# A change to a kernel

A Trainium2 kernel in raw Bass. Each change is traced through the code before it is run; then its result is given, and at the end why.

## The inputs

From the reference program:

~~~python
kernel_name = 'mk_early_fusion_embed_d1_tok_img256_r4_73974f'
~~~

The reference program's inputs, by name, type and shape:

~~~text
x: float32 [64, 64, 64, 3]
x_txt: int32 [64, 77]
L0_tok_fc0_w: float32 [3, 32]
L0_tok_fc0_b: float32 [32]
L0_tok_ln0_g: float32 [32]
L0_tok_ln0_b: float32 [32]
L0_tok_w1r: float32 [4, 32, 32, 12, 12]
L0_tok_w1i: float32 [4, 32, 32, 12, 12]
L0_tok_w2r: float32 [4, 32, 32, 12, 12]
L0_tok_w2i: float32 [4, 32, 32, 12, 12]
L0_tok_conv_w: float32 [4, 32, 32]
L0_tok_conv_b: float32 [4, 32]
L0_tok_ln_g: float32 [4, 32]
L0_tok_ln_b: float32 [4, 32]
L0_tok_fc1_w: float32 [32, 128]
L0_tok_fc1_b: float32 [128]
L0_tok_fc2_w: float32 [128, 64]
L0_tok_fc2_b: float32 [64]
L0_tok_fc3_w: float32 [64, 1]
L0_tok_fc3_b: float32 [1]
L0_txt_token_emb: float32 [8000, 64]
L0_txt_instr_emb: float32 [1024, 64]
L0_txt_arg_emb: float32 [1024, 64]
L0_txt_gamma: float32 [64]
L0_txt_beta: float32 [64]
L0_attn_W_qkv: float32 [192, 64]
L0_attn_W_proj: float32 [64, 64]
L0_attn_b_proj: float32 [64]
L0_attn_temperature: float32 [1]
L0_ffn_route_id: int32 [64]
L0_ffn_Wi: float32 [128, 64]
L0_ffn_bi: float32 [128]
L0_ffn_Wr: float32 [2, 16, 128, 128]
L0_ffn_br: float32 [2, 16, 128]
L0_ffn_Ws: float32 [2, 1, 128, 128]
L0_ffn_bs: float32 [2, 1, 128]
L0_ffn_Wo: float32 [64, 128]
L0_ffn_bo: float32 [64]
~~~

## The kernel

This version passes the check below. Parts that the changes do not touch are left out, as marked.

~~~python
import numpy as np
import concourse.bass as bass
from concourse import mybir
from contextlib import ExitStack
F32 = mybir.dt.float32
I32 = mybir.dt.int32
ALU = mybir.AluOpType
ACT = mybir.ActivationFunctionType
AX = mybir.AxisListType
IMGS, Y, X, C = 64, 64, 64, 32
PAIRS = IMGS // 2
KX, KYH = 12, 12
KY = 2 * KYH
MODES = KYH * KX
LAYERS = 4
CH = C // 2
STEM = 0
COUPLES = PAIRS // 2
TRIG = 2 * KX
EPS = 1e-5
TXT = 77
TOK = Y + TXT
TH = (TXT + 1) // 2
GATHERS = 8
WCH = MODES // COUPLES
ROWBUFS = 4
def at_least(eng, sem, value):
    if isinstance(value, int) and value <= 0:
        return
    eng.wait_ge(sem, value)
def waits_apart(eng, passed):
    eng.sem_inc(passed, 1)
# ... lines 33 to 36 left out
def each_step(eng, step, drain, per):
    couple(step, 0, per)
    couple(step, 1, per)
    with eng.Fori(2, COUPLES - 1) as i:
# ... lines 41 to 49 left out
def token_network(nc, t, tokens):
    with ExitStack() as ctx:
        def sb(name, shape, dt=F32):
            return ctx.enter_context(nc.sbuf_tensor(name, shape, dt))
        def sem(name):
            return ctx.enter_context(nc.semaphore(name))
        h_dram = nc.dram_tensor("h_scratch", [PAIRS, 128, 16 * 128], F32).ap()
        g_dram = nc.dram_tensor("g_scratch", [KY, 2, IMGS, 2, 6 * CH * 2], F32).ap()
        wsb = sb("wsb", [128, MODES, 2, C])
        xsb = sb("xsb", [128, MODES, IMGS])
        hc = [sb(f"hc{p}", [128, 16, 128]) for p in range(2)]
        ho = [sb(f"ho{h}", [128, 8, 128]) for h in range(2)]
        hp = [sb(f"hp{p}", [128, 2, C, 2, 16]) for p in range(2)]
        zb = [sb(f"zb{p}", [128, 2, 512]) for p in range(2)]
        gin = sb("gin", [128, 4, 2, KX // 2, CH])
        gt = [sb(f"gt{p}", [128, CH, 4, 2, KX // 2]) for p in range(2)]
        asb = [sb(f"asb{p}", [128, 2 * KX, C, 2]) for p in range(2)]
        sq = [sb(f"sq{u}", [128, C + 1, 16]) for u in range(2)]
        sql = [sb(f"sql{u}", [128, 2, C + 1, 8]) for u in range(2)]
        zt = [sb(f"zt{h}", [128, 2, 512]) for h in range(2)]
        var = [sb(f"var{u}", [128, 16]) for u in range(2)]
        rstd = [sb(f"rstd{u}", [128, 16]) for u in range(2)]
# ... lines 72 to 78 stand in the diff
        hst = [wsb[:, 16 * p:16 * p + 16].rearrange("p m s c -> p (m s c)") for p in range(2)]
        ident = sb("ident", [128, 128])
        d1 = sb("d1", [128, 2, 2 * KX, 2])
        cy = sb("cy", [128, KY])
        gbx = sb("gbx", [128, LAYERS, 2, C])
# ... lines 84 to 87 left out
        cw = sb("cw", [128, LAYERS, 2 * C])
        cwm = sb("cwm", [128, LAYERS, 2])
        cwl = sb("cwl", [128, 2 * C])
        cb = sb("cb", [64, LAYERS, C])
        cbm = sb("cbm", [64, LAYERS])
# ... lines 93 to 103 left out
        idx = sb("idx", [128, 3, TH], I32)
        emb = sb("emb", [128, TH, 64])
        txt_gb = sb("txt_gb", [128, 2, 64])
        tstat = sb("tstat", [128, TH])
        tmhalf = sb("tmhalf", [128, TH])
# ... lines 109 to 112 left out
        more = sb("more", [128, TH - 25, 64])
        by_row = lambda flat: flat.rearrange("p (a n) -> p a n", n=64)
        a2_rows = [by_row(tile[:].rearrange("p u n -> p (u n)")) for tile in a2]
        rows1 = [(slice(0, C), by_row(a1[:].rearrange("p y n -> p (y n)"))), (slice(C, TH), a2_rows[0][:, 0:TH - C])]
        rows2 = [(slice(0, 9), a2_rows[0][:, 7:16]), (slice(9, 25), a2_rows[1]), (slice(25, TH), more[:])]
        ps = ctx.enter_context(nc.psum_tensor("ps", [128, 8, 512], F32))
        def is_last(s):
            return isinstance(s, int) and s == LAYERS
        def main_ps(s, h, u):
            return ps[:, u if is_last(s) else 2 * h + u, :]
        t_mid, t_last = ps[:, 4, :], ps[:, 2, :]
        z_mid, z_last = [ps[:, 5 + c, :] for c in range(2)], [ps[:, 6 + c, 0:128] for c in range(2)]
        x_ps = ps[:, 6, 0:2 * MODES]
        a_ps = ps[:, 7, 0:8 * TRIG * 2]
        f1_ps, f2_ps, f3_ps = ps[:, 4:8, :], ps[:, 4:6, :], ps[:, 3, :]
# ... lines 128 to 131 left out
        passed = sem("passed")
# ... lines 133 to 152 left out
        hc_ready = sem("hc_ready")
# ... lines 154 to 159 left out
        zl_psr = sem("zl_psr")
        zl_ready = sem("zl_ready")
        h_out = [sem(f"h_out{h}") for h in range(2)]
        h_in = [[sem(f"h_in{p}{h}") for h in range(2)] for p in range(2)]
# ... lines 164 to 170 stand in the diff
        a1_ready = sem("a1_ready")
        f2_psr = sem("f2_psr")
        a2_ready = sem("a2_ready")
        f3_psr = sem("f3_psr")
# ... lines 175 to 180 left out
        tnorm = sem("tnorm")
        trstd_ready = sem("trstd_ready")
# ... lines 183 to 189 left out
        TNORM = 16
        NCONST = 16 * len(loads)
        NLATE = 16 * len(late_loads)
        def rank(s, g):
            return s * PAIRS + g
# ... lines 195 to 203 stand in the diff
            return tile[0:64 + 2 * TRIG].rearrange("k e (v c r) -> k c (e v) r", v=2, r=8)[:, c:c + n]
        def hp_unit(b, h, u):
            return hp[b][:, u, :, :, 8 * h:8 * h + 8].rearrange("p c v r -> p (c v) r")
        @block.sync
        def _(sp):
# ... lines 209 to 222 left out
            def load_w(s, i):
                if not (isinstance(i, int) and i == 0 and isinstance(s, int) and s == 0):
                    sp.wait_ge(w_cent, s * COUPLES + i)
                    waits_apart(sp, passed)
                sp.dma_start(wsb[:, bass.ds(i * WCH, WCH)], t["w"][bass.ds(s, 1), :, bass.ds(i * WCH, WCH)]
# ... lines 228 to 230 left out
            def store_h(s, g, h):
                sp.wait_ge(hc_ready, 4 * rank(s, g) + 2 * h + 2)
                waits_apart(sp, passed)
# ... lines 234 to 237 left out
            def load_gt(b, g):
                for c in range(2):
                    src = g_dram[:, c, bass.ds(2 * g, 2)].rearrange("k m b n -> k (m b n)")
                    sp.dma_start(gin[64 * c:64 * c + KY].rearrange("k m s a c -> k (m s a c)"), src).then_inc(gt_in[b], 16)
                    for n in range(2):
                        sp.dma_start(gin[64 * c + 32:64 * c + 32 + KY, :, n].rearrange("k m a c -> k m (a c)"),
                                     src.rearrange("k (m s n) -> k m s n", m=4, s=2)[:, :, 1 - n]).then_inc(gt_in[b], 16)
            def stem_step(i, p, h):
                g = 2 * i + p
                if behind(i, p, h, 0, 2):
                    if p == 0 and h == 0:
                        load_w(0, i)
                    if h == 1 and (nxt := behind(i, p, 0, -4, 2)):
                        sp.wait_ge(main_ready, 2 * rank(0, g) + 2)
                        waits_apart(sp, passed)
# ... lines 253 to 256 left out
            def between(s, final):
                for h in range(2):
                    sp.wait_ge(h_out[h], 16 * PAIRS * s)
                waits_apart(sp, passed)
# ... lines 261 to 276 stand in the diff
                waits_apart(sp, passed)
                load_gt(1 if final else 0, 1)
            def layer_pass(s):
                between(s, False)
                def step(i, p, h):
# ... lines 282 to 284 left out
                    if nxt := where(i, p, h, -2):
                        sp.wait_ge(main_ready, 2 * rank(s, g) + h + 1)
                        waits_apart(sp, passed)
                        load_h(0, *nxt)
                    if h == 1 and behind(i, p, h, 0, 2) and (nxt := where(i, p, 0, -4)):
                        sp.wait_ge(gt_ready, rank(s, g) + 1 - PAIRS + 1)
                        waits_apart(sp, passed)
# ... lines 292 to 297 left out
            def last_pass(s):
                between(s, True)
                def step(i, p, h):
                    g = 2 * i + p
                    if behind(i, p, h, 0, 2) and (nxt := where(i, p, h, -4)):
                        if h == 0:
                            sp.wait_ge(gt_ready, rank(s, g) + 1 - PAIRS + 1)
                            waits_apart(sp, passed)
                            load_gt(p, nxt[0])
                        sp.wait_ge(main_ready, 2 * rank(s, g) + h + 1)
                        waits_apart(sp, passed)
                        load_h(p, *nxt)
                    if h == 0 and (c := behind(i, p, 1, 4, 2)):
                        n = 2 * c[0] + c[1]
                        sp.wait_ge(hst_ready, 2 * n + 2)
                        waits_apart(sp, passed)
                        for m in range(2):
                            for k in range(2):
                                for u in range(2):
                                    row = 32 * (2 * k + u)
                                    sp.dma_start(
                                        tokens[bass.ds(2 * n + m, 1)].rearrange("a y x -> (a y) x")[0:Y]
                                        .rearrange("(e k u v) x -> k u v e x", k=2, u=2, v=2)[k, u],
                                        hst[c[1]][row:row + 2].rearrange("v (e m x) -> v m e x", m=2, x=64)[:, m]
                                        ).then_inc(tok_out[c[1]], 16)
                    if isinstance(i, int) and i == COUPLES - 1 and p == 0 and h == 0:
                        sp.wait_ge(tnorm, TNORM)
                        sp.dma_start(tokens[:, Y:Y + TH, :], emb[0:64]).then_inc(txt_out, 16)
                        sp.dma_start(tokens[:, Y + TH:TOK, :], emb[64:128, 0:TXT - TH]).then_inc(txt_out, 16)
                each_step(sp, step, 2, 2)
            with sp.Fori(1, LAYERS) as s:
                layer_pass(s)
            last_pass(LAYERS)
# ... lines 331 to 334 left out
        def _(pe):
            pe.wait_ge(const_in, NCONST)
            pe.wait_ge(consts_ready, CONSTS)
            def widen_stem(p, i, h):
                q = 2 * (2 * i + p) + h
                at_least(pe, norm_ready, 2 * q - 2)
# ... lines 341 to 347 left out
            def widen(s, b, g, h):
                q = 2 * rank(s, g) + h
                pe.wait_ge(norm_ready, 2 * q if is_last(s) else 2 * q - 2)
                if h == 0:
                    if is_last(s):
                        pe.wait_ge(zl_ready, 8 * g + 8)
                    else:
                        for c in range(2):
                            pe.wait_ge(zb_ready[c], rank(s, g) - PAIRS + 1)
# ... lines 357 to 360 left out
            def conv(s, b, g, h):
                if is_last(s):
                    pe.wait_ge(h_in[b][h], 16 * ((LAYERS - 1) * PAIRS * (1 - b) + (g - b) // 2 + 1) if isinstance(g, int)
                               else loaded_last(b, g))
                else:
                    pe.wait_ge(h_in[b][h], 16 * (rank(s, g) - PAIRS + 1))
                if isinstance(g, int) and g == 0 and h == 0:
                    pe.wait_ge(cw_ready, s)
                waits_apart(pe, passed)
                for r in range(8):
                    for u in range(2):
                        for m in range(2):
                            k = slice(64 * u, 64 * u + 64)
                            last = nc.tensor.matmul(main_ps(s, h, u)[64 * m:64 * m + 64, r:512:8],
                                                    hc[b][k, 8 * h + r, 64 * m:64 * m + 64], cwl[k],
                                                    start=False, stop=True, skip_group_check=True,
                                                    tile_position=(64 * u, 64 * m))
# ... lines 378 to 386 left out
            def i1(s, g, first, end):
                if first == 0:
                    pe.wait_ge(gt_ready, rank(s, g) - PAIRS + 1)
                    pe.wait_ge(x_ready, PAIRS * s if isinstance(g, int) and g < 3 else rank(s, g) - 2)
                    waits_apart(pe, passed)
# ... lines 392 to 395 left out
            def i1_last(b, g, h, e):
                if h == 0 and e == 0:
                    pe.wait_ge(gt_ready, rank(LAYERS, g) - PAIRS + 1)
                if isinstance(g, int):
                    at_least(pe, zl_ready, 8 * g + 4 * h + 2 * e)
                waits_apart(pe, passed)
# ... lines 402 to 415 left out
            def turn_last(g, h, k):
                n = 4 * rank(LAYERS, g) + 2 * h
                pe.wait_ge(norm_ready, n + 2)
                pe.wait_ge(hc_ready, n + k)
# ... lines 420 to 423 left out
            def f1(s, b, g, j):
# ... lines 425 to 429 left out
                for k in range(8):
                    for a in range(2):
                        for u in range(2):
                            row = 64 * a + 32 * u
                            last = nc.tensor.matmul(a_ps[row:row + 32, 2 * TRIG * k:2 * TRIG * k + 2 * TRIG],
                                                    hp[b][:, u, 8 * j + k].rearrange("p v r -> p (v r)"),
                                                    d1[:, a].rearrange("p x s -> p (x s)"),
                                                    start=True, stop=True, tile_position=(0, row))
                last.then_inc(a_psr, 1)
            def f2(s, b, g, m):
                if m == 0:
                    pe.wait_ge(a_ready, 4 * rank(s, g) + 4)
                    at_least(pe, x_ready, rank(s, g))
                for a in range(6):
                    for c in range(2):
                        o = KY * (6 * m + a)
                        last = nc.tensor.matmul(x_ps[64 * c:64 * c + 64, o:o + KY],
                                                asb[b][:, KX * m + 2 * a + c].rearrange("y c s -> y (c s)"),
                                                cy[:], start=True, stop=True, tile_position=(0, 64 * c))
# ... lines 449 to 466 left out
            def layer(s):
                def pair(g):
                    return None if isinstance(g, int) and not 0 <= g < PAIRS else g
# ... lines 470 to 495 left out
                    step(g)
                with pe.Fori(3, PAIRS - 1) as g:
                    step(g)
# ... lines 499 to 521 stand in the diff
                at_least(pe, a2_ready, n)
                pe.wait_ge(zl_ready, batches_before(g, h, k))
                for y in range(4):
                    rows = slice(32 * y, 32 * y + 32)
                    last = nc.tensor.matmul(f1_ps[:, y, :], fc1[rows],
                                            ho[h][rows, 4 * k:4 * k + 4, :].rearrange("c a n -> c (a n)"),
                                            start=True, stop=True, tile_position=(32 * y, 0))
                last.then_inc(f1_psr, 1)
            def batches_before(g, h, k):
                n = 8 * g + 4 * h + 2 * k + 16
                return min(n, 8 * PAIRS) if isinstance(n, int) else n
            def fc2_rows(g, h, k):
                n = 4 * g + 2 * h + k
                for u in range(2):
                    pe.wait_ge(a1_ready, 2 * n + u + 1)
                    for v in range(2):
                        last = nc.tensor.matmul(f2_ps[64 * v:64 * v + 64, u, :], fc2[:], a1[:, 2 * u + v, :],
                                                start=True, stop=True, tile_position=(0, 64 * v))
                last.then_inc(f2_psr, 1)
            def fc3_rows(g, h):
                pe.wait_ge(a2_ready, 4 * g + 2 * h + 2)
                at_least(pe, hst_ready, 2 * g + h)
                for k in range(2):
                    for u in range(2):
                        row = 32 * (2 * k + u)
                        last = nc.tensor.matmul(f3_ps[row:row + 32], fc3[:], a2[k][:, u, :],
                                                start=True, stop=True, tile_position=(0, row))
                last.then_inc(f3_psr, 1)
            def loaded_last(b, g):
                return 8 * (g - b) + 16 + 16 * (LAYERS - 1) * PAIRS * (1 - b)
# ... lines 552 to 575 left out
            with pe.Fori(1, LAYERS) as s:
                mix(s)
                i1(s, 0, 0, 16)
                layer(s)
            mix(LAYERS)
# ... lines 581 to 586 left out
        def _(act):
# ... lines 588 to 599 left out
            def gelu(s, g, h, u):
# ... lines 601 to 604 left out
                act.wait_ge(zt_ready, 4 * (rank(s, g) - PAIRS) + 2 * h + u + 1)
                nc.scalar.activation(hp_unit(0, h, u), zt[h][:, u].rearrange("p (n r) -> p n r", r=8), ACT.Gelu
                                     ).then_inc(hp_ready, 1)
            def hc_copy(s, g, h, k):
                if k == 0:
                    at_least(act, h_out[h], 16 * rank(s, g))
                act.wait_ge(t_ready, 4 * rank(s, g) + 2 * h + k + 1)
                dst = ho[h][:, 4 * k:4 * k + 4].rearrange("p a n -> p (a n)")
                if s is STEM:
                    nc.scalar.activation(dst, t_mid, ACT.Identity, bias=stem_gb[:, 1:2], scale=stem_gb[:, 0:1]).then_inc(hc_ready, 1)
                else:
                    nc.scalar.copy(dst, t_mid).then_inc(hc_ready, 1)
# ... lines 617 to 619 left out
            def affine(g, h, k):
                act.wait_ge(t_ready, 4 * rank(LAYERS, g) + 2 * h + k + 1)
                nc.scalar.activation(ho[h][:, 4 * k:4 * k + 4].rearrange("p a n -> p (a n)"), t_last, ACT.Identity,
                                     bias=lnp[:, 1:2], scale=lnp[:, 0:1]).then_inc(hc_ready, 1)
            def a_copy(s, b, g, j):
                act.wait_ge(a_psr, 4 * rank(s, g) + j + 1)
                nc.scalar.copy(asb[b][:, :, 8 * j:8 * j + 8, :].rearrange("p x g s -> p g x s"),
                               a_ps.rearrange("p (g x s) -> p g x s", g=8, s=2)).then_inc(a_ready, 1)
            def z_copy(s, g):
                act.wait_ge(z_psr, rank(s, g) - PAIRS + 1)
                nc.scalar.copy(z_part(zb[0], CH, CH), z_mid[1][0:64 + 2 * TRIG].rearrange("k (c e n) -> k c e n", c=CH, e=2)
                               ).then_inc(zb_ready[1], 1)
            def x_copy(s, g):
                act.wait_ge(x_psr, rank(s, g) + 1)
                dst, src = xsb[:, :, bass.ds(2 * g, 2)], x_ps.rearrange("p (m k) -> p k m", m=2)
                if s is STEM:
                    nc.scalar.activation(dst, src, ACT.Copy, scale=stem_gb[:, 2:3]).then_inc(x_ready, 1)
                else:
                    nc.scalar.copy(dst, src).then_inc(x_ready, 1)
            def coefficients(s, g, n):
                if n == 0:
                    act.wait_ge(gt_in[0], 96 * (rank(s, g) - PAIRS + 1))
                dst, src = gt[0][:, :, :, n, :], gin[:, :, n].rearrange("k m a c -> k c m a")
                if n == 0:
                    nc.scalar.copy(dst, src)
                else:
                    nc.scalar.activation(dst, src, ACT.Copy, scale=side[:]).then_inc(gt_ready, 1)
            def stem():
                def step(i, p, h):
# ... lines 649 to 654 left out
                    if t:
                        hc_copy(STEM, *t, 0)
# ... lines 657 to 662 left out
                    if t:
                        hc_copy(STEM, *t, 1)
                each_step(act, step, 3, 2)
            def layer(s):
                def even(i, p):
                    here, old, older, nxt = (where(i, p, 0, lag) for lag in (0, 2, 4, -2))
                    if older:
                        hc_copy(s, older[0], 1, 0)
                    if here:
                        square(s, here[0], 0, 0)
                    if older:
                        hc_copy(s, older[0], 1, 1)
                    if here:
                        square(s, here[0], 0, 1)
                    if old:
                        gelu(s, old[0], 1, 0)
                        hc_copy(s, old[0], 0, 0)
                    if here and nxt:
# ... lines 681 to 691 stand in the diff
                        square(s, here[0], 1, 0)
                        square(s, here[0], 1, 1)
                    if old:
                        for j in range(4):
# ... lines 696 to 707 stand in the diff
            def gelu1(g, h, k):
                act.wait_ge(f1_psr, 4 * g + 2 * h + k + 1)
                for u in range(2):
                    nc.scalar.activation(a1[:, 2 * u:2 * u + 2, :], f1_ps[:, 2 * u:2 * u + 2, :], ACT.Gelu, bias=fc1b[:]
                                         ).then_inc(a1_ready, 1)
            def gelu2(g, h, k):
                act.wait_ge(f2_psr, 4 * g + 2 * h + k + 1)
                at_least(act, f3_psr, 2 * g + h)
# ... lines 716 to 730 left out
                        affine(*c, 1)
                each_step(act, step, 2, 2)
            stem()
            act.sem_inc(hp_ready, 4 * PAIRS)
# ... lines 735 to 745 stand in the diff
        @block.vector
        def _(dve):
            def text_rows():
                n = 0
                def link(*ins):
# ... lines 751 to 756 left out
                link(*[v.memset(tile, 0.0) for tile in (*add, *top)], v.memset(idx[:], 0), v.memset(tmhalf[:], -0.5))
                dve.wait_ge(txt_in, 48)
                link(v.tensor_scalar(add[0][:, PAD + 1:], state[:, 0:TXT - 1], 5.0, None, ALU.is_equal))
                link(v.tensor_tensor(top[0][:, PAD:], add[0][:, PAD:], pos, ALU.mult))
                b = 0
                for d in (1, 2, 4, 8, 16, 32, 64):
                    link(v.tensor_tensor(add[1 - b][:, PAD:], add[b][:, PAD:], add[b][:, PAD - d:PAD - d + TXT], ALU.add),
                         v.tensor_tensor(top[1 - b][:, PAD:], top[b][:, PAD:], top[b][:, PAD - d:PAD - d + TXT], ALU.max))
                    b = 1 - b
                link(v.tensor_tensor(args, pos, top[b][:, PAD:], ALU.subtract))
                for half in range(2):
# ... lines 768 to 787 stand in the diff
            def text_end(n):
                v, wide = nc.vector, [128, TH, 64]
                if n == 0:
                    dve.wait_ge(trstd_ready, 1)
                    v.tensor_tensor(emb[:], emb[:], tstat[:].unsqueeze(2).to_broadcast(wide), ALU.mult).then_inc(tnorm, 1)
                if n == 1:
                    dve.wait_ge(tnorm, TNORM - 2)
                    v.tensor_tensor(emb[:], emb[:], txt_gb[:, 0:1, :].to_broadcast(wide), ALU.mult).then_inc(tnorm, 1)
                if n == 2:
                    dve.wait_ge(tnorm, TNORM - 1)
                    v.tensor_tensor(emb[:], emb[:], txt_gb[:, 1:2, :].to_broadcast(wide), ALU.add).then_inc(tnorm, 1)
# ... lines 799 to 801 left out
            small = [(cb[:], cbm[:], [64, LAYERS, C]),
                     (cw[:, 0:LAYERS - 1].rearrange("p l (c v) -> p l v c", v=2), cwm[:, 0:LAYERS - 1], [128, LAYERS - 1, 2, C]),
                     (cw[:, LAYERS - 1].rearrange("p (v c) -> p v c", v=2), cwm[:, LAYERS - 1], [128, 2, C]),
# ... lines 805 to 819 left out
            nc.vector.memset(ps[:, 5:7, :], 0.0).then_inc(consts_ready, 1)
# ... lines 821 to 823 left out
            def reduce(s, g, h, u):
                n = 4 * rank(s, g) + 2 * h + u
                dve.wait_ge(sq_ready, n + 1)
                if s is STEM:
                    at_least(dve, root_ready, 2 * g + h - 1)
                    dst, src = sums[h][:, u], sq[u][:].rearrange("p c n -> p n c")
                    nc.vector.tensor_reduce(dst, src, axis=AX.X, op=ALU.add).then_inc(var_ready, 1)
                    return
                at_least(dve, rstd_ready, n - 1)
                if is_last(s):
                    dst, src = var[u][:].rearrange("p (v r) -> p v r", v=2), sql[u][:].rearrange("p v c r -> p v r c")
                else:
                    dst, src = var[u][:], sq[u][:].rearrange("p c n -> p n c")
                nc.vector.tensor_reduce(dst, src, axis=AX.X, op=ALU.add).then_inc(var_ready, 1)
            def normalise(s, g, h, u):
# ... lines 839 to 844 left out
                else:
                    at_least(dve, hp_ready, n - 3)
# ... lines 847 to 881 left out
            def z_copy(s, g):
                dve.wait_ge(z_psr, rank(s, g) - PAIRS + 1)
                nc.vector.tensor_copy(z_part(zb[0], 0, CH), z_mid[0][0:64 + 2 * TRIG].rearrange("k (c e n) -> k c e n", c=CH, e=2)
                                      ).then_inc(zb_ready[0], 1)
            def z_copy_last(b, g, h, e):
                dve.wait_ge(zl_psr, 4 * g + 2 * h + e + 1)
                for c in range(2):
                    nc.vector.tensor_copy(z_part_last(zb[b], CH * c + 8 * h + 4 * e, 4),
                                          z_last[c][0:64 + 2 * TRIG].rearrange("k (c n r) -> k c n r", c=4, r=8)
                                          ).then_inc(zl_ready, 1)
            def coefficients(b, g):
                dve.wait_ge(gt_in[b], 48 * (g - b) + 96 + 96 * (LAYERS - 1) * PAIRS * (1 - b))
                for n in range(2):
                    dst, src = gt[b][:, :, :, n, :], gin[:, :, n].rearrange("k m a c -> k c m a")
                    if n == 0:
                        nc.vector.tensor_copy(dst, src)
                    else:
                        nc.vector.tensor_scalar(dst, src, side[:], None, ALU.mult).then_inc(gt_ready, 1)
            def w_sum(s, i):
# ... lines 901 to 903 left out
                nc.vector.tensor_reduce(wmean[:], wsb[:, bass.ds(i * WCH, WCH)],
                                        axis=AX.X, op=ALU.add).then_inc(w_mean, 1)
            def stem():
                def step(i, p, h):
# ... lines 908 to 914 left out
                    if here:
                        for u in range(2):
                            reduce(STEM, g, h, u)
# ... lines 918 to 925 left out
            def layer(s):
                def even(i, p):
# ... lines 928 to 934 left out
                    if here:
                        reduce(s, *here, 0)
                    if old:
                        bias(s, *old, 1)
                    if here:
                        reduce(s, *here, 1)
                def odd(i, p):
                    here, old = where(i, p, 1, 0), where(i, p, 1, 1)
                    if old:
                        normalise(s, *old, 0)
                        gain(s, *old, 0)
                        bias(s, *old, 0)
                    if here:
# ... lines 948 to 959 stand in the diff
                        w_sum(s, i)
                each_step(dve, lambda i, p, h: odd(i, p) if h else even(i, p), 2, 2)
            def last_pass(s):
                def step(i, p, h):
# ... lines 964 to 972 left out
                    if h == 1 and (soon := where(i, p, 0, -4)):
                        coefficients(p, soon[0])
                    if behind(i, p, h, 0, 2):
                        reduce(s, 2 * i + p, h, 0)
                    if nxt:
                        z_copy_last(1 - p, *nxt, 1)
                    if behind(i, p, h, 0, 2):
                        reduce(s, 2 * i + p, h, 1)
# ... lines 981 to 985 left out
            def out_copy(g, h, b):
                dve.wait_ge(f3_psr, 2 * g + h + 1)
                if h == 0:
# ... lines 989 to 1017 stand in the diff
                    z_copy_last(0, 0, h, e)
            coefficients(1, 1)
            last_pass(LAYERS)
        @block.gpsimd
        def _(pool):
# ... lines 1023 to 1025 left out
            def rstds(s, g, h, u):
                pool.wait_ge(var_ready, 4 * rank(s, g) + 2 * h + u + 1)
                nc.gpsimd.tensor_tensor(rstd[u][:], var[u][:], mhalf[:], ALU.pow).then_inc(rstd_ready, 1)
            def w_centre(s, i):
                k = COUPLES * s + i
                chunk = wsb[:, bass.ds(i * WCH, WCH)]
# ... lines 1032 to 1034 left out
                waits_apart(pool, passed)
# ... lines 1036 to 1040 left out
                waits_apart(pool, passed)
# ... lines 1042 to 1051 left out
            def stem():
                for i in range(COUPLES):
                    w_centre(STEM, i)
                    if i == 1:
                        pool.wait_ge(idx_ready, 6)
                    if i > 0:
                        gather(GATHERS * (i - 1), min(GATHERS, 3 * TH - GATHERS * (i - 1)))
                pool.wait_ge(tnorm, TNORM - 3)
                nc.gpsimd.tensor_tensor(tstat[:], tstat[:], tmhalf[:], ALU.pow).then_inc(trstd_ready, 1)
            def gather(first, count):
                for k, c in [divmod(n, TH) for n in range(first, first + count)]:
                    dst = emb[:, c, :] if k == 0 else [tile[:, c - at.start, :] for at, tile in (rows1, rows2)[k - 1]
                                                       if at.start <= c < at.stop][0]
                    nc.gpsimd.indirect_dma_start(
                        out=dst, out_offset=None, in_=t[("token_emb", "instr_emb", "arg_emb")[k]],
                        in_offset=bass.IndirectOffsetOnAxis(ap=idx[:, k, c:c + 1], axis=0)).then_inc(gathered, 16)
            stem()
            pool.sem_inc(rstd_ready, 4 * PAIRS)
            with pool.Fori(1, LAYERS) as s:
                run_pass(s)
            run_pass(LAYERS, final=True)
BLK = TOK // 3
KEYS = 119
KEY0 = [0, 11, 22]
HEADS, HD = 8, 8
HID, EXPERTS = 128, 16
QPAD = 160
assert 3 * BLK == TOK and KEY0[2] + KEYS == TOK
def attention_and_experts(nc, t, tokens, out):
    with ExitStack() as ctx:
        def sb(name, shape, dt=F32):
            return ctx.enter_context(nc.sbuf_tensor(name, shape, dt))
        def sem(name):
            return ctx.enter_context(nc.semaphore(name))
# ... lines 1086 to 1131 left out
        route = sb("route", [1, IMGS], I32)
        ps = ctx.enter_context(nc.psum_tensor("pst", [128, 8, 512], F32))
        s_ps = ps[:, 0:2, 0:4 * KEYS]
        p_ps = ps[0:KEYS, 2:4, :]
        o_ps = ps[:, 4, 0:3 * HEADS * (HD + 1)]
        fr_ps = [ps[:, 5, :], ps[:, 6, :]]
# ... lines 1138 to 1195 left out
        def _(sp):
# ... lines 1197 to 1208 left out
            def step(i, p, b):
                if b == 0 and at(i, p, 0, 0):
                    if not (isinstance(i, int) and i == 0):
                        sp.wait_ge(h1_ready, num(i, p) - 1)
                        waits_apart(sp, t_passed)
                    load(xr[p], i, p, xr_in[p])
                if b == 0 and at(i, p, 0, 0) and (c := at(i, p, 0, -6)):
                    sp.wait_ge(xn_ready, num(i, p) + 1)
                    waits_apart(sp, t_passed)
                    load(xs[p], c[0], c[1], xs_in[p])
                if b == 2 and (c := at(i, p, 0, 6)):
                    sp.wait_ge(fin_ready, num(c[0], c[1]) + 1)
                    waits_apart(sp, t_passed)
# ... lines 1222 to 1228 left out
        def _(pe):
# ... lines 1230 to 1232 left out
            def front1(i, p):
# ... lines 1234 to 1236 left out
                waits_apart(pe, t_passed)
# ... lines 1238 to 1254 left out
            def scores(i, p, b):
# ... lines 1256 to 1260 left out
                waits_apart(pe, t_passed)
# ... lines 1262 to 1289 left out
            def back_o(i, p):
                g = num(i, p)
                pe.wait_ge(osb_ready, g + 1)
                pe.wait_ge(q_ready, min(g + 3, PAIRS) if isinstance(g, int) else g + 3)
                waits_apart(pe, t_passed)
# ... lines 1295 to 1302 left out
            def back_y(i, p):
# ... lines 1304 to 1306 left out
                waits_apart(pe, t_passed)
# ... lines 1308 to 1365 left out
        def _(act):
# ... lines 1367 to 1375 left out
            def qk_copy(i, p):
# ... lines 1377 to 1379 left out
                nc.scalar.copy(kT[:].rearrange("d m n -> d (m n)"), fr_ps[1][:, 0:2 * TOK]).then_inc(k_ready, 1)
# ... lines 1381 to 1391 left out
            def pT_copy(i, p, b):
# ... lines 1393 to 1395 left out
                nc.scalar.copy(pT[:].rearrange("k h n -> k (h n)"), p_ps.rearrange("k a n -> k (a n)")).then_inc(pT_ready, 1)
            def oT_copy(i, p):
                act.wait_ge(oT_psr, num(i, p) + 1)
                nc.scalar.copy(oT[0:64].rearrange("d b n -> d (b n)"), fr_ps[0][0:64, 0:384]).then_inc(oT_ready, 1)
            def yT_copy(i, p):
                act.wait_ge(yT_psr, num(i, p) + 1)
                nc.scalar.copy(yT[0:64].rearrange("d b n -> d (b n)"), ff_ps[0:64, 0:384]).then_inc(yT_ready, 1)
# ... lines 1403 to 1441 left out
        def _(dve):
# ... lines 1443 to 1455 left out
            def norm(x, n, sq, st, mu, va, chain, base, va_ready, g, free):
                wide = [128, 3, 64]
# ... lines 1458 to 1462 left out
                nc.vector.tensor_tensor(n[:], x[:], mu[:].unsqueeze(2).to_broadcast(wide), ALU.subtract).then_inc(chain, 1)
# ... lines 1464 to 1552 left out
        def _(pool):
            pool.wait_ge(t_setup, 6)
            def power(va, rs, va_ready, rs_ready, i, p):
                g = num(i, p)
                pool.wait_ge(va_ready, g + 1)
                waits_apart(pool, t_passed)
                nc.gpsimd.tensor_scalar(va[:], va[:], 1.0 / 64, EPS, ALU.mult, ALU.add).then_inc(rs_ready, 1)
                pool.wait_ge(rs_ready, 2 * g + 1)
                nc.gpsimd.tensor_tensor(rs[:], va[:], mh[:], ALU.pow).then_inc(rs_ready, 1)
            def keys(i, p, m):
# ... lines 1563 to 1566 left out
                wide = [128, HEADS // 2, TOK]
# ... lines 1568 to 1702 left out
~~~

## The check

Each version is built for the chip and then run in the instruction-level simulator with its race detector on. The run must end, and the outputs must be finite and agree with the reference within bounds. A version can fail by a data race, a semaphore race, a deadlock, NaN or inf, wrong values, a read of memory that it has not written, or a refusal by the build. The simulator fills memory that was never written with NaN and refuses most reads of bytes that still belong to an earlier tile.

## Change 1, to the kernel above

~~~diff
--- before.py
+++ after.py
@@ -72,7 +72,8 @@
         mhalf = sb("mhalf", [128, 16])
         sums, root, inv, step = ([sb(f"{n}{h}", [128, 2, 16]) for h in range(2)] for n in ("sums", "root", "inv", "step"))
         wmean = sb("wmean", [128, WCH, 2])
-        gs = [sb(f"gs{n}", [2 * IMGS, 2, 2, KX // 2, CH]) for n in range(ROWBUFS)]
+        gs = [flat[:, 768 * n:768 * n + 768].rearrange("p (g b s a c) -> p g b s a c", g=2, b=2, s=2, c=CH)
+              for flat in (hp[1][:].rearrange("p u c v r -> p (u c v r)"), asb[1][:].rearrange("p x c s -> p (x c s)")) for n in range(2)]
         xin = [sb(f"xin{p}", [128, 2, 128]) for p in range(2)]
         a1 = sb("a1", [128, 4, 512])
         a2 = [sb(f"a2{k}", [128, 2, 512]) for k in range(2)]
@@ -164,7 +165,7 @@
         gt_in = [sem(f"gt_in{p}") for p in range(2)]
         mix_ready = sem("mix_ready")
         gs_part = sem("gs_part")
-        gs_ready = sem("gs_ready")
+        gs_ready = [sem(f"gs_ready{b}") for b in range(2)]
         g_out = [sem(f"g_out{n}") for n in range(ROWBUFS)]
         gt_ready = sem("gt_ready")
         f1_psr = sem("f1_psr")
@@ -195,9 +196,10 @@
         def where(i, p, h, lag):
             c = behind(i, p, h, lag, 2)
             return c and (2 * c[0] + c[1], c[2])
-        def stored(eng, s, r):
-            if r >= ROWBUFS:
-                eng.wait_ge(g_out[r % ROWBUFS], 32 * (KY // ROWBUFS * (s - 1) + r // ROWBUFS))
+        def stored(eng, s, e):
+            at_least(eng, g_out[e % ROWBUFS], 32 * (KY // 2 // ROWBUFS * (s - 1) + e // ROWBUFS))
+        def by_group(bank):
+            return bank.rearrange("i (a s g c) -> i g s a c", s=2, g=2, c=CH)
         def z_part(tile, c, n):
             return tile[0:64 + 2 * TRIG].rearrange("k e (c n) -> k c e n", n=16)[:, c:c + n]
         def z_part_last(tile, c, n):
@@ -261,16 +263,16 @@
                 for b in range(2 if final else 1):
                     for h in range(2):
                         load_h(b, b, h)
-                for r in range(KY):
-                    row = (s - 1) * KY + r
-                    sp.wait_ge(gs_ready, row + 1)
+                for e in range(KY // 2):
+                    for b in range(2):
+                        sp.wait_ge(gs_ready[b], KY // 2 * (s - 1) + e + 1)
                     waits_apart(sp, passed)
-                    for b in range(2):
-                        sp.dma_start(g_dram[r, :, :, b, :].rearrange("g i n -> i g n"),
-                                     gs[r % ROWBUFS][64 * b:64 * b + IMGS].rearrange("i g s a c -> i g (s a c)")
-                                     ).then_inc(g_out[r % ROWBUFS], 16)
+                    for j in range(2):
+                        sp.dma_start(g_dram[2 * e + j].rearrange("g i b n -> i g (b n)"),
+                                     gs[e % ROWBUFS][64 * j:64 * j + 64].rearrange("i g b s a c -> i g (b s a c)")
+                                     ).then_inc(g_out[e % ROWBUFS], 16)
                 for n in range(ROWBUFS):
-                    sp.wait_ge(g_out[n], 32 * (KY // ROWBUFS) * s)
+                    sp.wait_ge(g_out[n], 32 * (KY // 2 // ROWBUFS) * s)
                     waits_apart(sp, passed)
                 load_gt(0, 0)
                 sp.wait_ge(gt_ready, (s - 1) * PAIRS + 1)
@@ -499,23 +501,28 @@
                 for g in range(PAIRS - 1, PAIRS + 2):
                     step(g)
             def mix(s):
+                before = KY // 2 * (s - 1)
                 pe.wait_ge(x_ready, PAIRS * s)
                 pe.wait_ge(w_cent, COUPLES * s)
+                pe.wait_ge(hc_ready, 4 * PAIRS * s)
                 waits_apart(pe, passed)
-                for r in range(KY):
-                    row = (s - 1) * KY + r
-                    if r >= ROWBUFS:
-                        pe.wait_ge(gs_ready, row - ROWBUFS + 1)
+                for e in range(KY // 2):
+                    if e >= 4:
+                        for b in range(2):
+                            pe.wait_ge(gs_ready[b], before + e - 3)
                         waits_apart(pe, passed)
                     for a in range(6):
-                        for b in range(2):
-                            k = slice(64 * b, 64 * b + 64)
-                            last = nc.tensor.matmul(
-                                ps[64 * b:64 * b + IMGS, r % ROWBUFS, 64 * a:64 * a + 64],
-                                xsb[k, KY * a + r, :], wsb[k, KY * a + r].rearrange("k s c -> k (s c)"),
-                                start=True, stop=True, tile_position=(64 * b, 64 * b))
+                        for j in range(2):
+                            for b in range(2):
+                                k, mode = slice(64 * b, 64 * b + 64), KY * a + 2 * e + j
+                                last = nc.tensor.matmul(
+                                    ps[64 * j:64 * j + 64, 2 * (e % 4) + b, 64 * a:64 * a + 64],
+                                    xsb[k, mode, :], wsb[k, mode].rearrange("k s c -> k (s c)"),
+                                    start=True, stop=True, tile_position=(64 * b, 64 * j))
                     last.then_inc(mix_ready, 1)
-                pe.wait_ge(gs_ready, KY * s)
+                for b in range(2):
+                    pe.wait_ge(gs_ready[b], KY // 2 * s)
+                waits_apart(pe, passed)
             def fc1_rows(g, h, k):
                 n = 4 * g + 2 * h + k
                 pe.wait_ge(hc_ready, 4 * PAIRS * LAYERS + n + 1)
@@ -681,11 +688,10 @@
                         coefficients(s, nxt[0], 0)
                     if old:
                         gelu(s, old[0], 1, 1)
-                        hc_copy(s, old[0], 0, 1)
+                    if here and nxt:
+                        coefficients(s, nxt[0], 1)
                     if older:
                         x_copy(s, older[0])
-                    if here and nxt:
-                        coefficients(s, nxt[0], 1)
                 def odd(i, p):
                     here, old, nxt = (where(i, p, 0, lag) for lag in (0, 2, -2))
                     if here:
@@ -696,12 +702,19 @@
                             if j == 3 and nxt:
                                 z_copy(s, nxt[0])
                             a_copy(s, 0, old[0], j)
+                            if j == 0:
+                                hc_copy(s, old[0], 0, 1)
                     elif nxt:
                         z_copy(s, nxt[0])
                     if here:
                         gelu(s, here[0], 0, 0)
                         gelu(s, here[0], 0, 1)
                 each_step(act, lambda i, p, h: odd(i, p) if h else even(i, p), 2, 2)
+            def mix(s):
+                for e in range(KY // 2):
+                    stored(act, s, e)
+                    act.wait_ge(mix_ready, KY // 2 * (s - 1) + e + 1)
+                    nc.scalar.copy(gs[e % ROWBUFS][:, :, 1], by_group(ps[:, 2 * (e % 4) + 1, 0:KX * C])).then_inc(gs_ready[1], 1)
             def conv_weights(s):
                 act.wait_ge(main_ready, 2 * PAIRS * s)
                 nc.scalar.copy(cwl[:], cw[:, bass.ds(s - 1, 1)].rearrange("p a n -> p (a n)")).then_inc(cw_ready, 1)
@@ -735,11 +748,13 @@
             act.wait_ge(late_in, NLATE)
             with act.Fori(1, LAYERS) as s:
                 conv_weights(s)
+                mix(s)
                 for c in range(2):
                     coefficients(s, 0, c)
                 z_copy(s, 0)
                 layer(s)
             conv_weights(LAYERS)
+            mix(LAYERS)
             for h in range(2):
                 act.wait_ge(h_out[h], 16 * PAIRS * LAYERS)
             last_pass(LAYERS)
@@ -768,20 +783,24 @@
                     k, r, w = TH * half, slice(64 * half, 64 * half + 64), TH if half == 0 else TXT - TH
                     for m, src in enumerate((state[r, k:k + w], add[b][r, PAD + k:PAD + k + w], args[r, k:k + w])):
                         v.tensor_copy(idx[r, m, 0:w], src).then_inc(idx_ready, 1)
-            def text_norm():
-                v, wide, n = nc.vector, [128, TH, 64], 0
+            def chained(n):
                 def link(*ins):
                     nonlocal n
                     for x in ins:
                         x.then_inc(tnorm, 1)
                     n += len(ins)
                     dve.wait_ge(tnorm, n)
+                return link
+            def text_sum():
+                v, wide, link = nc.vector, [128, TH, 64], chained(0)
                 dve.wait_ge(gathered, 16 * 3 * TH)
                 for rows in (rows1, rows2):
                     link(*[v.tensor_tensor(emb[:, piece], emb[:, piece], tile, ALU.add) for piece, tile in rows])
                 link(v.tensor_reduce(tstat[:], emb[:], axis=AX.X, op=ALU.add))
                 link(v.tensor_scalar(tstat[:], tstat[:], 1.0 / 64, None, ALU.mult))
                 link(v.tensor_tensor(emb[:], emb[:], tstat[:].unsqueeze(2).to_broadcast(wide), ALU.subtract))
+            def text_squares():
+                v, link = nc.vector, chained(TNORM - 8)
                 link(*[v.tensor_tensor(tile, emb[:, piece], emb[:, piece], ALU.mult) for piece, tile in rows1])
                 link(*[v.tensor_reduce(tstat[:, piece], tile, axis=AX.X, op=ALU.add) for piece, tile in rows1])
                 link(v.tensor_scalar(tstat[:], tstat[:], 1.0 / 64, EPS, ALU.mult, ALU.add))
@@ -948,12 +967,11 @@
                         reduce(s, *here, 0)
                     if old:
                         normalise(s, *old, 1)
-                    if here:
-                        reduce(s, *here, 1)
-                    if old:
                         gain(s, *old, 1)
                     if nxt := where(i, p, 0, -2):
                         z_copy(s, nxt[0])
+                    if here:
+                        reduce(s, *here, 1)
                     if old:
                         bias(s, *old, 1)
                     if here and p == 0:
@@ -989,29 +1007,29 @@
                     at_least(dve, tok_out[b], 64 * (g - b))
                 nc.vector.tensor_scalar(hst[b][:, 512 * h:512 * h + 512], f3_ps, fc3b[:], None, ALU.add).then_inc(hst_ready, 1)
             def mix(s):
-                for r in range(KY):
-                    stored(dve, s, r)
-                    dve.wait_ge(mix_ready, (s - 1) * KY + r + 1)
-                    copy = nc.vector.tensor_copy(gs[r % ROWBUFS][:].rearrange("i g s a c -> i g s a c"),
-                                                 ps[:, r % ROWBUFS, 0:KX * C].rearrange("i (a s g c) -> i g s a c", s=2, g=2, c=CH))
-                    if r == 0:
+                for e in range(KY // 2):
+                    stored(dve, s, e)
+                    dve.wait_ge(mix_ready, KY // 2 * (s - 1) + e + 1)
+                    copy = nc.vector.tensor_copy(gs[e % ROWBUFS][:, :, 0], by_group(ps[:, 2 * (e % 4), 0:KX * C]))
+                    if e == 0:
                         copy.then_inc(gs_part, 1)
                         dve.wait_ge(gs_part, s)
-                        dc = gs[0][0:IMGS, :, 0, 0, :]
+                        dc = gs[0][0:IMGS, :, 0, 0, 0, :]
                         copy = nc.vector.tensor_tensor(dc, dc, cb[:, bass.ds(s - 1, 1), :]
                                                        .rearrange("p a (g c) -> p (a g) c", g=2), ALU.add)
-                    copy.then_inc(gs_ready, 1)
+                    copy.then_inc(gs_ready[0], 1)
             stem()
             dve.wait_ge(x_ready, PAIRS)
             nc.vector.tensor_scalar(xsb[:, 0, :], xsb[:, 0, :], stem_gb[:, 3:4], None, ALU.add).then_inc(dc_ready, 1)
             dve.sem_inc(gain_ready, 4 * PAIRS)
-            text_norm()
             dve.wait_ge(late_in, NLATE)
+            mix(1)
+            text_sum()
             with dve.Fori(1, LAYERS) as s:
-                mix(s)
                 z_copy(s, 0)
                 layer(s)
-            mix(LAYERS)
+                mix(s + 1)
+            text_squares()
             coefficients(0, 0)
             for h in range(2):
                 for e in range(2):
~~~

### Trace

1. The hunks in order.
- Tiles: `gs` loses its own SBUF and becomes four 768-float views, two in `hp[1]` and two in `asb[1]`.
- Semaphores: `gs_ready` becomes a pair, one per bank half `b`.
- Helpers: `stored` counts 12 steps per layer instead of 24; `by_group` is new.
- SP `between`: 12 steps of two DMAs, each from one partition half of `gs`.
- PE `mix`: two modes per step, all eight PSUM banks, a new wait on `hc_ready`.
- ACT `layer`: `hc_copy(.., 0, 1)` moves after `a_copy` j=0, and `coefficients(.., 1)` moves ahead of `x_copy`. ACT gains `mix`, called before each layer and before the last pass.
- DVE text: `text_norm` is split into `text_sum` and `text_squares` on `tnorm`.
- DVE `odd`: `reduce(.., 1)` moves after `gain` and `z_copy`.
- DVE `mix`: copies only the b=0 bank. Main order: `mix(1)`, `text_sum()`, then a loop ending in `mix(s + 1)`, then `text_squares()`.

2. Sizes of the views. `hp[1]` holds 2·32·2·16 = 2048 floats per partition and the views use 0..1535. `asb[1]` holds 24·32·2 = 1536 floats, used exactly. One view is g2·b2·s2·a6·c16 = 768. SBUF use shrinks.

3. Are `hp[1]` and `asb[1]` free during a mix? The printed layer code uses `hp_unit(0, h, u)` and `a_copy(s, 0, ...)`, so layers touch index 0. If the stem alternates over both, PE `mix(1)` waits `x_ready` ≥ 32. The last x copy follows f2's reads of `asb`, and f2 waits `a_ready`, which follows f1's reads of `hp`. Both writers of `gs` wait `mix_ready`, so they come after that. Closed for the printed lines by `pe.wait_ge(x_ready, PAIRS * s)`.

4. Mix matmuls. For e=0, a=0 the order is (j0,b0) to bank 0 partitions 0-63, (j0,b1) to bank 1 partitions 0-63, (j1,b0) to bank 0 partitions 64-127, (j1,b1) to bank 1 partitions 64-127. Row tile b always writes its own bank, so the two row tiles never share one. The Trainium skill's PSUM page names sharing as the collision case. For e=3 the banks are 6 and 7; for e=4 they are 0 and 1 again, after both `gs_ready[b]` ≥ before+1. The last step, e=11, takes banks 6 and 7 after before+8, which is e=7's copy. Mode index KY·a+2e+j reaches 120+23 = 143.

5. Banks 4 to 7 are new to the mix. Bank 4 is `t_mid`, and its last reader `hc_copy` is covered by `hc_ready` ≥ 4·32·s: 128 after the stem. `x_ready` covers bank 6 as `x_ps`, and through `a_ready` bank 7. Is the zero fill `nc.vector.memset(ps[:, 5:7, :], 0.0)` destroyed for `z_mid`, which is read on partitions 0..111? The mix leaves finite values in columns 0..383. Bank 6 already received `x_ps` on all 128 partitions in the stem, so one half of z already met nonzero finite leftovers. The deciding table rows and `i1`'s matmul lines are left out; no fault is shown.

6. Copies and stores. `by_group` gives i,g,s,a,c with sizes 2,2,6,16, and `gs[..][:, :, 0]` gives the same. These are four free dims, as in the replaced DVE copy. The new ACT copy has four as well, while the other printed ACT operands have at most three. Is that legal there? The SBUF page of the Trainium skill describes an operand as a 4-D layout beside a channel count, but it does not say that ACTIVATE takes the full form. A residual build risk stays open. The DMA writes `g_dram[2e+j]` as i,g,(b n) = 64,2,384 from 64,2,(2·2·6·16 = 384), which matches.

7. Reuse of `gs`. At s=1, e=4, `stored` waits `g_out[0]` ≥ 32·(0+1) = 32, which is the two DMAs of e=0. At s=2, e=0 it waits 96, and each slot gets 3·32 = 96 per layer. SP waits for both `gs_ready[b]` before a store. For the dc add, the DVE waits `gs_part` ≥ s and only the add increments `gs_ready[0]`, so counts are 12 per layer on both semaphores.

8. Text chain counts. `text_sum` starts at 0: rows1 gives 2, rows2 gives 5, the reduce 6, the scale 7, the subtract 8. `text_squares` starts at `TNORM - 8` = 8: two products give 10, two reduces 12, the tensor_scalar 13. `text_end` supplies the other three, up to 16. The numbers themselves agree.

9. Who waits on the second part? GpSimd's `stem()` ends with `pool.wait_ge(tnorm, TNORM - 3)`, a wait for 13, and no hunk touches it. Only after it come the pow, `pool.sem_inc(rstd_ready, 4 * PAIRS)` and the loop of `run_pass(s)`. Formerly `text_norm()` ran before the DVE layer loop and brought `tnorm` to 13. Now the DVE brings it only to 8 before the loop, and `text_squares()` stands after the loop.

10. Can the DVE reach `text_squares()` without GpSimd? In layer 1 the first reduce is (1,0,0,0), n = 4·32 = 128, with `at_least(dve, rstd_ready, n - 1)`, so 127 is needed. Does the stem raise `rstd_ready`? Its reduce branch uses `root_ready` and returns, and the `sem_inc` of 128 after GpSimd's `stem()` exists to make up the missing counts. The printed increments of `rstd_ready` are that one and `rstds`, both on GpSimd; `rstds` for layers runs in `run_pass`, beyond the blocked wait. The DVE therefore stops at its first reduce in layer 1.

11. Could another path lift `tnorm` from 8 to 13? `text_end(0)` waits `trstd_ready` ≥ 1, which GpSimd raises after the same blocked wait; `text_end(1)` and `text_end(2)` wait 14 and 15. A second cycle exists anyway: `mix(2)` on the DVE needs `mix_ready`, and PE `mix(2)` needs `w_cent` ≥ 32, while the layer weights are centred after GpSimd's stem. No printed line breaks either cycle.

12. The start of the run up to there. `mix(1)` on PE needs `w_cent` ≥ 16, given in GpSimd's stem before the `tnorm` wait. `text_sum` needs all gathers, also issued before it. Both complete. The moved ACT and DVE calls in `layer` matter only later.

13. Weighing. The views, banks and counts of the first mix show no printed race. The four-dim ACT operand is a possible build refusal, unproved. The cycle is certain on every schedule: GpSimd waits for `tnorm` 13 from `text_squares`, which lies behind a DVE loop whose first reduce waits on `rstd_ready` from GpSimd. The forecast is a deadlock in layer 1.

Verdict before the run: it deadlocks (chance of passing: 3 in 100).

### Result

The version deadlocked.

~~~text
DeadlockException: Deadlock detected!
simulate(): machine quiescent with 8 timeline(s) still parked — deadlock:
  Core 0: PL waits for DVE, DVE waits for PL.
  The program has branches, so an instruction said to be still to come may never run.
  Core 0: PL is stuck at I-11244 (TensorTensor, kernel.py:1078): tnorm (Sem165) is 8 and must be >= 13. DVE I-10266 (TensorTensor, kernel.py:804) would add 1, but comes 290 instructions after I-9607, where DVE is stuck; 7 more instructions would add to it.
  Core 0: DVE is stuck at I-9607 (TensorReduce, kernel.py:856): rstd_ready (Sem120) is 0 and must be >= 127. PL I-11245 (EventSemaphore, just after kernel.py:1078) would add 128, but comes 1 instruction after I-11244, where PL is stuck; 64 more instructions would add to it.
  Core 0: ACT is stuck at I-7883 (Activation, kernel.py:605): var_ready (Sem116) is 128 and must be >= 129. DVE I-9607 (TensorReduce, kernel.py:856) would add 1, but DVE is stuck at it; 63 more instructions would add to it.
  Core 0: SP is stuck at I-413 (EventSemaphore, just before kernel.py:238): main_ready (Sem114) is 66 and must be >= 67. PE I-3270 (Matmult, kernel.py:376) adds 1 on each pass of its loop, and PE is stuck in that loop at I-3393; 25 more instructions would add to it.
  Core 0: PE is stuck at I-3393 (EventSemaphore, just before kernel.py:361): norm_ready (Sem121) is 128 and must be >= 130. DVE I-9617 (TensorTensor, kernel.py:868) would add 1, but comes 5 
~~~

## Trying a fix

Steps 9 and 10 found this cycle: `tnorm` is 8 of 13 for PL, and `rstd_ready` is 0 of 127 for DVE. The repair moves GpSimd's wait and power behind its layer loop, keeping `text_squares()` late, as the change intended.

~~~diff
--- before.py
+++ after.py
@@ -1075,6 +1075,4 @@
                     if i > 0:
                         gather(GATHERS * (i - 1), min(GATHERS, 3 * TH - GATHERS * (i - 1)))
-                pool.wait_ge(tnorm, TNORM - 3)
-                nc.gpsimd.tensor_tensor(tstat[:], tstat[:], tmhalf[:], ALU.pow).then_inc(trstd_ready, 1)
             def gather(first, count):
                 for k, c in [divmod(n, TH) for n in range(first, first + count)]:
@@ -1088,4 +1086,6 @@
             with pool.Fori(1, LAYERS) as s:
                 run_pass(s)
+            pool.wait_ge(tnorm, TNORM - 3)
+            nc.gpsimd.tensor_tensor(tstat[:], tstat[:], tmhalf[:], ALU.pow).then_inc(trstd_ready, 1)
             run_pass(LAYERS, final=True)
 BLK = TOK // 3
~~~

GpSimd now adds 128 to `rstd_ready` and serves the layers without needing `text_squares()`. That function raises `tnorm` to 13 before the last pass, and `text_end(0)` still waits for `trstd_ready`. `fc1_rows` waits for `zl_ready`, raised after the squares, so `a1` and `a2` stay safe. The remaining risk is the moved layer calls and the shared `gs` views, which the deadlock kept from running; left-out lines decide those, but a pass is likelier. Chance of passing: 84 in 100.

The patched version passed the check.

The passing run confirms that the cycle is gone and that the moved layer calls and the `gs` views hold together in the simulator; it was not run on a chip, and no hunk was tested alone. The try was wrong that the deadlock kept the `gs` views from running: ACT, PE and SP were stuck in layer 1, past the first mix, which had filled and stored those views; only the later mixes had not run. This is a cure: the power needs a `tnorm` of 13, which `text_squares()` completes, so the patch gives up no start that change 1 had left it. Calling `text_squares()` before the DVE's loop would also break the cycle, but would take back its late place.

## Why change 1 failed

A queue stopped at a wait issues nothing behind it; the code's program order and the message both show this. Before the change, `text_norm()` did the whole chain ahead of the DVE's layer loop, so GpSimd's wait could end without anything from that loop. A chip would hang too: the Trainium skill's page on debugging hangs names an unsatisfiable set of semaphore waits as a cause.

The trace in hindsight. The forecast was right, and steps 8 to 10 decided it.

Step 11's second cycle through `w_cent` rests on the left-out lines of GpSimd's `run_pass` and was not seen by itself; it has the same root, the wait at the end of `stem()`, and the patched version lacks that wait there. Step 10 likewise leans on `run_pass` for the layer `rstds`, and the message agrees with it. Steps 3 and 5 left table, stem and `i1` lines unseen. Step 1 miscounted the mix: a step takes two rows, which are twelve modes, six values of `a` by two of `j`.

Step 6 cites a page which lists ScalarE among the engines whose operands it describes by that 4-D layout beside the channel count, but which, as step 6 says, does not say that ACTIVATE takes the full form. The build risk that step 6 left open did not come about: the failing version was already built and run with the four-dim ACT copy, and the patched version keeps it. It also keeps the `gs` views in `hp[1]` and `asb[1]`, in which the checker finds no fault.

To carry over. When a producer's chain is split and part of it moves behind other waits, such as those of a loop, recount its semaphore at the split and find every wait for the later counts; no such wait, on any engine, may stand ahead of work that those other waits need.
